# Rolling the pB pass into hardware loops on the tensor, vector and scalar engines, with the edge-payload pipeline re-indexed to match

A Trainium2 kernel in raw Bass, reviewed for correctness before it was run.

## The reference

~~~python
import numpy as np
import jax
import jax.numpy as jnp
def _softmax(x, axis=-1):
    return jax.nn.softmax(x, axis=axis)
def _gelu(x):
    return jax.nn.gelu(x, approximate=True)
def _silu(x):
    return jax.nn.silu(x)
def _sigmoid(x):
    return jax.nn.sigmoid(x)
def _layernorm(x, axis=-1, eps=1e-05):
    m = jnp.mean(x, axis=axis, keepdims=True)
    v = jnp.var(x, axis=axis, keepdims=True)
    return (x - m) / jnp.sqrt(v + eps)
def _scatter_add(tgt, idx, src, axis=0):
    return tgt.at[idx].add(src)
def _segment_sum(src, seg, n):
    return jax.ops.segment_sum(src, seg, n)
kernel_name = 'mk_gnn_preln_d4_gnn_r8_732382'
def setup_inputs(seed: int=0):
    np.random.seed(seed)
    _w = jnp.asarray
    def _rec_inputs():
        import jax
        import jax.numpy as jnp
        _gk = jax.random.key(seed)
        x = -0.000202 + 1 * jax.random.normal(jax.random.fold_in(_gk, 1), (6250, 128), jnp.float32)
        _s = jax.random.randint(jax.random.fold_in(_gk, 2), (100000,), 0, 6250, jnp.int32)
        _d = jax.random.randint(jax.random.fold_in(_gk, 3), (100000,), 0, 6250, jnp.int32)
        _loop = jnp.arange(6250, dtype=jnp.int32)
        src = jnp.concatenate([_s, _d, _loop])
        dst = jnp.concatenate([_d, _s, _loop])
        _o = jnp.argsort(dst, stable=True)
        src = src[_o]
        dst = dst[_o]
        edge_attr_64 = 0.000189758 + 1.00013 * jax.random.normal(jax.random.fold_in(_gk, 11), (206250, 64), jnp.float32)
        edge_weight = jax.random.uniform(jax.random.fold_in(_gk, 13), (206250,), jnp.float32, 0.0, 0.999998)
        return (x, src, dst, edge_attr_64, edge_weight)
    x, src, dst, edge_attr_64, edge_weight = _rec_inputs()
    def _L0_gnn_setup():
        import jax, jax.numpy as jnp
        import numpy as np
        N, E, D, H = (6250, 100000, 128, 4)
        DH = D // H
        BN_EPS = 1e-05
        key = jax.random.key(seed)
        ks = jax.random.split(key, 16)
        s = 0.02
        inp = {'x': jax.random.normal(ks[0], (N, D), dtype=jnp.float32), 'edge_index': jax.random.randint(ks[1], (2, E), 0, N, dtype=jnp.int64), 'Wk': jax.random.normal(ks[2], (D, D), dtype=jnp.float32) * s, 'bk': jnp.zeros((D,), jnp.float32), 'Wm': jax.random.normal(ks[3], (D, D), dtype=jnp.float32) * s, 'bm': jnp.zeros((D,), jnp.float32), 'Wq': jax.random.normal(ks[4], (D, D), dtype=jnp.float32) * s, 'bq': jnp.zeros((D,), jnp.float32), 'W1': jax.random.normal(ks[5], (D, D), dtype=jnp.float32) * s, 'b1': jnp.zeros((D,), jnp.float32), 'gamma': jnp.ones((D,), jnp.float32), 'beta': jnp.zeros((D,), jnp.float32), 'W2': jax.random.normal(ks[6], (D, D), dtype=jnp.float32) * s, 'b2': jnp.zeros((D,), jnp.float32)}
        return inp
    _L0_gnn_all = _L0_gnn_setup()
    _L0_gnn_in = {k: v for k, v in _L0_gnn_all.items() if k in ('Wk', 'bk', 'Wm', 'bm', 'Wq', 'bq', 'W1', 'b1', 'gamma', 'beta', 'W2', 'b2')}
    del _L0_gnn_all
    def _L1_gnn_setup():
        import jax, jax.numpy as jnp
        import numpy as np
        N_NODES = 6250
        N_EDGES = 100000
        IN_F = 128
        OUT_F = 128
        HEADS = 8
        HEAD_DIM = OUT_F // HEADS
        EDGE_F = 64
        key = jax.random.key(seed)
        ks = jax.random.split(key, 12)
        s = 0.05
        return {'node_features': jax.random.normal(ks[0], (N_NODES, IN_F), jnp.float32), 'edge_index': jax.random.randint(ks[1], (2, N_EDGES), 0, N_NODES, jnp.int32), 'edge_features': jax.random.normal(ks[2], (N_EDGES, EDGE_F), jnp.float32), 'Wq': jax.random.normal(ks[3], (IN_F, OUT_F), jnp.float32) * s, 'bq': jnp.zeros((OUT_F,), jnp.float32), 'Wk': jax.random.normal(ks[4], (IN_F, OUT_F), jnp.float32) * s, 'bk': jnp.zeros((OUT_F,), jnp.float32), 'Wv': jax.random.normal(ks[5], (IN_F, OUT_F), jnp.float32) * s, 'bv': jnp.zeros((OUT_F,), jnp.float32), 'We': jax.random.normal(ks[6], (EDGE_F, HEADS), jnp.float32) * s, 'be': jnp.zeros((HEADS,), jnp.float32), 'Wo': jax.random.normal(ks[7], (OUT_F, OUT_F), jnp.float32) * s, 'bo': jnp.zeros((OUT_F,), jnp.float32)}
    _L1_gnn_all = _L1_gnn_setup()
    _L1_gnn_in = {k: v for k, v in _L1_gnn_all.items() if k in ('Wq', 'bq', 'Wk', 'bk', 'Wv', 'bv', 'We', 'be', 'Wo', 'bo')}
    del _L1_gnn_all
    def _L2_gnn_setup():
        import jax, jax.numpy as jnp
        import numpy as np
        N_NODES = 6250
        N_EDGES = 100000
        IN_F = 128
        OUT_F = 32
        HEADS = 4
        NEG_SLOPE = 0.2
        EPS = 1e-10
        def _xavier(key, shape):
            fan_in, fan_out = (shape[-2], shape[-1])
            bound = float(np.sqrt(6.0 / (fan_in + fan_out)))
            return jax.random.uniform(key, shape, jnp.float32, -bound, bound)
        key = jax.random.key(seed)
        kx, ke, kw, ks, kd = jax.random.split(key, 5)
        x = jax.random.normal(kx, (N_NODES, IN_F), jnp.float32)
        edge_index = jax.random.randint(ke, (2, N_EDGES), 0, N_NODES, jnp.int32)
        W = _xavier(kw, (HEADS, IN_F, OUT_F))
        a_src = _xavier(ks, (HEADS, OUT_F, 1))
        a_dst = _xavier(kd, (HEADS, OUT_F, 1))
        return {'x': x, 'edge_index': edge_index, 'W': W, 'a_src': a_src, 'a_dst': a_dst}
    _L2_gnn_all = _L2_gnn_setup()
    _L2_gnn_in = {k: v for k, v in _L2_gnn_all.items() if k in ('W', 'a_src', 'a_dst')}
    del _L2_gnn_all
    def _L3_gnn_setup():
        import jax, jax.numpy as jnp
        import numpy as np
        N = 12500
        D = 128
        E = 75000
        key = jax.random.key(seed)
        k = jax.random.split(key, 7)
        x = jax.random.normal(k[0], (N, D), dtype=jnp.float32)
        edge_index = jax.random.randint(k[1], (2, E), 0, N, dtype=jnp.int32)
        edge_weight = jax.random.uniform(k[2], (E,), dtype=jnp.float32)
        s = 1.0 / np.sqrt(D)
        W1 = jax.random.uniform(k[3], (D, D), minval=-s, maxval=s, dtype=jnp.float32)
        b1 = jax.random.uniform(k[4], (D,), minval=-s, maxval=s, dtype=jnp.float32)
        W2 = jax.random.uniform(k[5], (D, D), minval=-s, maxval=s, dtype=jnp.float32)
        b2 = jax.random.uniform(k[6], (D,), minval=-s, maxval=s, dtype=jnp.float32)
        return {'x': x, 'edge_index': edge_index, 'edge_weight': edge_weight, 'W1': W1, 'b1': b1, 'W2': W2, 'b2': b2}
    _L3_gnn_all = _L3_gnn_setup()
    _L3_gnn_in = {k: v for k, v in _L3_gnn_all.items() if k in ('W1', 'b1', 'W2', 'b2')}
    del _L3_gnn_all
    return {'x': x, 'src': src, 'dst': dst, 'edge_attr_64': edge_attr_64, 'edge_weight': edge_weight, 'L0_gnn_Wk': _L0_gnn_in['Wk'], 'L0_gnn_bk': _L0_gnn_in['bk'], 'L0_gnn_Wm': _L0_gnn_in['Wm'], 'L0_gnn_bm': _L0_gnn_in['bm'], 'L0_gnn_Wq': _L0_gnn_in['Wq'], 'L0_gnn_bq': _L0_gnn_in['bq'], 'L0_gnn_W1': _L0_gnn_in['W1'], 'L0_gnn_b1': _L0_gnn_in['b1'], 'L0_gnn_gamma': _L0_gnn_in['gamma'], 'L0_gnn_beta': _L0_gnn_in['beta'], 'L0_gnn_W2': _L0_gnn_in['W2'], 'L0_gnn_b2': _L0_gnn_in['b2'], 'L1_gnn_Wq': _L1_gnn_in['Wq'], 'L1_gnn_bq': _L1_gnn_in['bq'], 'L1_gnn_Wk': _L1_gnn_in['Wk'], 'L1_gnn_bk': _L1_gnn_in['bk'], 'L1_gnn_Wv': _L1_gnn_in['Wv'], 'L1_gnn_bv': _L1_gnn_in['bv'], 'L1_gnn_We': _L1_gnn_in['We'], 'L1_gnn_be': _L1_gnn_in['be'], 'L1_gnn_Wo': _L1_gnn_in['Wo'], 'L1_gnn_bo': _L1_gnn_in['bo'], 'L2_gnn_W': _L2_gnn_in['W'], 'L2_gnn_a_src': _L2_gnn_in['a_src'], 'L2_gnn_a_dst': _L2_gnn_in['a_dst'], 'L3_gnn_W1': _L3_gnn_in['W1'], 'L3_gnn_b1': _L3_gnn_in['b1'], 'L3_gnn_W2': _L3_gnn_in['W2'], 'L3_gnn_b2': _L3_gnn_in['b2']}
def reference(x, src, dst, edge_attr_64, edge_weight, L0_gnn_Wk, L0_gnn_bk, L0_gnn_Wm, L0_gnn_bm, L0_gnn_Wq, L0_gnn_bq, L0_gnn_W1, L0_gnn_b1, L0_gnn_gamma, L0_gnn_beta, L0_gnn_W2, L0_gnn_b2, L1_gnn_Wq, L1_gnn_bq, L1_gnn_Wk, L1_gnn_bk, L1_gnn_Wv, L1_gnn_bv, L1_gnn_We, L1_gnn_be, L1_gnn_Wo, L1_gnn_bo, L2_gnn_W, L2_gnn_a_src, L2_gnn_a_dst, L3_gnn_W1, L3_gnn_b1, L3_gnn_W2, L3_gnn_b2):
    import jax
    import jax.numpy as jnp
    def _L0_gnn_ref(x, edge_index, Wk, bk, Wm, bm, Wq, bq, W1, b1, gamma, beta, W2, b2):
        import jax, jax.numpy as jnp
        import numpy as np
        N, E, D, H = (6250, 100000, 128, 4)
        DH = D // H
        BN_EPS = 1e-05
        src = edge_index[0]
        dst = edge_index[1]
        x_i = x[dst]
        x_j = x[src]
        key = (x_i @ Wk + bk).reshape(-1, H, DH)
        msg = (x_j @ Wm + bm).reshape(-1, H, DH)
        query = (x_j @ Wq + bq).reshape(-1, H, DH) / jnp.sqrt(jnp.float32(DH))
        scores = jnp.sum(query * key, axis=2)
        smax = jax.ops.segment_max(scores, src, num_segments=N)
        e = jnp.exp(scores - smax[src])
        ssum = jax.ops.segment_sum(e, src, num_segments=N)
        alpha = e / ssum[src]
        cnt = jax.ops.segment_sum(jnp.ones((scores.shape[0],), jnp.float32), src, num_segments=N)
        alpha = alpha * cnt[src][:, None]
        out_e = (msg * alpha[:, :, None]).reshape(-1, D)
        out = jax.ops.segment_sum(out_e, dst, num_segments=N)
        h = out @ W1 + b1
        mean = jnp.mean(h, axis=0)
        var = jnp.var(h, axis=0)
        h = (h - mean) * jax.lax.rsqrt(var + BN_EPS) * gamma + beta
        h = jax.nn.relu(h)
        return h @ W2 + b2
    def _L1_gnn_ref(node_features, edge_index, edge_features, Wq, bq, Wk, bk, Wv, bv, We, be, Wo, bo):
        import jax, jax.numpy as jnp
        import numpy as np
        N_NODES = 6250
        N_EDGES = 100000
        IN_F = 128
        OUT_F = 128
        HEADS = 8
        HEAD_DIM = OUT_F // HEADS
        EDGE_F = 64
        n_nodes = node_features.shape[0]
        scale = HEAD_DIM ** (-0.5)
        sources = edge_index[0]
        targets = edge_index[1]
        q = (node_features @ Wq + bq).reshape(n_nodes, HEADS, HEAD_DIM)
        k = (node_features @ Wk + bk).reshape(n_nodes, HEADS, HEAD_DIM)
        v = (node_features @ Wv + bv).reshape(n_nodes, HEADS, HEAD_DIM)
        q_t = q[targets]
        k_s = k[sources]
        v_s = v[sources]
        scores = jnp.sum(q_t * k_s, axis=-1) * scale + (edge_features @ We + be)
        max_s = jax.ops.segment_max(scores, targets, num_segments=n_nodes)
        e = jnp.exp(scores - max_s[targets])
        denom = jax.ops.segment_sum(e, targets, num_segments=n_nodes) + 1e-10
        probs = e / denom[targets]
        weighted = (probs[:, :, None] * v_s).reshape(scores.shape[0], -1)
        agg = jax.ops.segment_sum(weighted, targets, num_segments=n_nodes)
        return agg @ Wo + bo
    def _L2_gnn_ref(x, edge_index, W, a_src, a_dst):
        import jax, jax.numpy as jnp
        import numpy as np
        N_NODES = 6250
        N_EDGES = 100000
        IN_F = 128
        OUT_F = 32
        HEADS = 4
        NEG_SLOPE = 0.2
        EPS = 1e-10
        def _xavier(key, shape):
            fan_in, fan_out = (shape[-2], shape[-1])
            bound = float(np.sqrt(6.0 / (fan_in + fan_out)))
            return jax.random.uniform(key, shape, jnp.float32, -bound, bound)
        num_nodes = x.shape[0]
        h = jnp.einsum('ni,hio->nho', x, W)
        src, dst = (edge_index[0], edge_index[1])
        e_src = jnp.einsum('nho,ho->nh', h, a_src[..., 0])
        e_dst = jnp.einsum('nho,ho->nh', h, a_dst[..., 0])
        e = e_src[src] + e_dst[dst]
        e = jnp.where(e >= 0, e, NEG_SLOPE * e)
        seg_max = jax.ops.segment_max(e, dst, num_segments=num_nodes)
        e_max = jnp.maximum(seg_max, 0.0)
        exp_e = jnp.exp(e - e_max[dst])
        sum_exp = jax.ops.segment_sum(exp_e, dst, num_segments=num_nodes)
        alpha = exp_e / (sum_exp[dst] + EPS)
        weighted = alpha[..., None] * h[src]
        out = jax.ops.segment_sum(weighted, dst, num_segments=num_nodes)
        return out.reshape(num_nodes, -1)
    def _L3_gnn_ref(x, edge_index, edge_weight, W1, b1, W2, b2):
        import jax, jax.numpy as jnp
        import numpy as np
        N = 12500
        D = 128
        E = 75000
        row, col = (edge_index[0], edge_index[1])
        msgs = edge_weight[:, None] * x[row]
        agg = jax.ops.segment_sum(msgs, col, num_segments=x.shape[0])
        h = (agg + x) @ W1.T + b1 + agg * x @ W2.T + b2
        out = jax.nn.leaky_relu(h, negative_slope=0.2)
        return out
    edge_index = jnp.stack([src, dst])
    h = jnp.maximum(_layernorm(x, axis=-1), 0.0)
    x = x + _L0_gnn_ref(h, edge_index, L0_gnn_Wk, L0_gnn_bk, L0_gnn_Wm, L0_gnn_bm, L0_gnn_Wq, L0_gnn_bq, L0_gnn_W1, L0_gnn_b1, L0_gnn_gamma, L0_gnn_beta, L0_gnn_W2, L0_gnn_b2)
    h = jnp.maximum(_layernorm(x, axis=-1), 0.0)
    x = x + _L1_gnn_ref(h, edge_index, edge_attr_64, L1_gnn_Wq, L1_gnn_bq, L1_gnn_Wk, L1_gnn_bk, L1_gnn_Wv, L1_gnn_bv, L1_gnn_We, L1_gnn_be, L1_gnn_Wo, L1_gnn_bo)
    h = jnp.maximum(_layernorm(x, axis=-1), 0.0)
    x = x + _L2_gnn_ref(h, edge_index, L2_gnn_W, L2_gnn_a_src, L2_gnn_a_dst)
    h = jnp.maximum(_layernorm(x, axis=-1), 0.0)
    x = x + _L3_gnn_ref(h, edge_index, edge_weight, L3_gnn_W1, L3_gnn_b1, L3_gnn_W2, L3_gnn_b2)
    return x
_drawn_inputs = setup_inputs
def setup_inputs(seed=0):
    import zlib
    import numpy as np
    out = dict(_drawn_inputs(seed))
    spreads = {'L0_gnn_bk': (0.0, 0.8),
     'L0_gnn_bm': (0.0, 0.1),
     'L0_gnn_bq': (0.0, 0.8),
     'L0_gnn_b1': (0.0, 0.8),
     'L0_gnn_gamma': (1.0, 0.2),
     'L0_gnn_beta': (0.0, 0.385),
     'L0_gnn_b2': (0.0, 0.1),
     'L1_gnn_bq': (0.0, 0.8),
     'L1_gnn_bk': (0.0, 0.8),
     'L1_gnn_bv': (0.0, 0.1),
     'L1_gnn_be': (0.0, 0.8),
     'L1_gnn_bo': (0.0, 0.1)}
    factors = {'edge_attr_64': 5.735,
     'L0_gnn_Wk': 6.784,
     'L0_gnn_Wq': 8.0,
     'L1_gnn_Wq': 8.0,
     'L1_gnn_Wk': 8.0,
     'L1_gnn_We': 5.81,
     'L3_gnn_b1': 6.355,
     'L3_gnn_b2': 6.156}
    for name, (base, spread) in spreads.items():
        noise = np.random.default_rng([zlib.crc32(name.encode()), seed]).standard_normal(out[name].shape)
        drawn = base * np.exp(spread * noise) if base else spread * noise
        out[name] = jnp.asarray(drawn.astype(out[name].dtype))
    for name, factor in factors.items():
        out[name] = (out[name] * factor).astype(out[name].dtype)
    return out
~~~

## The kernel before

This version passed the check below.

Parts that the change does not touch are left out, as marked.

~~~python
from contextlib import ExitStack
import concourse.bass as bass
from concourse import mybir
F32 = mybir.dt.float32
I32 = mybir.dt.int32
I16 = mybir.dt.int16
BF16 = mybir.dt.bfloat16
ALU = mybir.AluOpType
ACT = mybir.ActivationFunctionType
AX = mybir.AxisListType
P = 128
N, D, E = 6250, 128, 206250
EF = 64
BPG = 4
NG = -(-N // (P * BPG))
NB = NG * BPG
NPAD = NB * P
GN = BPG * P
T = 1612
EP = P * T
K = 13
IT = T // K
assert EP >= E and T % (2 * K) == 0
PADN = 6271
assert N <= PADN < NPAD
NN = PADN // P + 1
C = 2048
LOGC, LOGP = 11, 7
KE = 2 * K
NPAY = EP // (P * KE)
PW = 16
PG = 5
PT = -(-(KE // 2) // PG)
KP = 2 * PG * PT
WE_AT = 16 * (PG - 1)
BIG = 1.0e30
H0, H1, H2 = 4, 8, 4
EPS = 1e-5
# ... lines 39 to 60 left out
def graph_layers_kernel(nc, A, out):
    with ExitStack() as ctx:
        def sb(name, shape, dt=F32):
            return ctx.enter_context(nc.sbuf_tensor(name, shape, dt))
        sems = {}
        def S(name):
            if name not in sems:
                sems[name] = ctx.enter_context(nc.semaphore(name))
# ... lines 69 to 75 left out
        def dram(name, shape, dt=F32):
            return nc.dram_tensor(name, shape, dt).ap()
        psB = ctx.enter_context(nc.psum_tensor("psB", [P, 4, 512], F32))
        psR = ctx.enter_context(nc.psum_tensor("psR", [P, 4, 512], F32))
# ... lines 80 to 84 left out
        HEADS_AT = 136 * (K + 1)
# ... lines 86 to 120 left out
        WS = 264
# ... lines 122 to 131 left out
        WORK = 14900
# ... lines 133 to 143 left out
        FM = 136
# ... lines 145 to 156 left out
        NEAR_K = WORK - NN * D
        NEAR_Q = NEAR_K - NN * D
# ... lines 159 to 164 left out
        X = region[:, 0:C]
        Y = region[:, C:2 * C]
        eid_i = region[:, 2 * C:3 * C].bitcast(I32)
        HT = T // 2
# ... lines 169 to 272 left out
        PB = Pass("pB", H0, 0, True, k0_t, q0_t, qxb_t, 12)
        PA = Pass("pA", H0, 32, False, qm0_t, k0_t, qxa_t, D)
# ... lines 275 to 295 left out
        SCATTER = [16 * nb_like(NG + 1 & ~1), 16 * nb_like(NG | 1)]
# ... lines 297 to 303 left out
        def constants_pool(g):
            g.memset(ident[:, :], 0.0).then_inc(S("c_fill"), 1)
            g.memset(before[:, :], 1.0).then_inc(S("c_fill"), 1)
            g.memset(after[:, :], 1.0).then_inc(S("c_fill"), 1)
            g.memset(ones[:, :], 1.0).then_inc(S("consts"), 1)
# ... lines 309 to 325 left out
        CONSTS = 10
        ZERO_ROWS = EP // (4 * P)
        ZERO_FIRST, ZERO_BETWEEN = 104, 5
        NZEROS = 1 + 2 + NG
# ... lines 330 to 376 left out
        DUMMIES = 23
# ... lines 378 to 424 left out
        NLOADS = 6 + 6 + 3 + 3 + 3 + 2 + 1 + 6
        NDUMMY = 5
# ... lines 427 to 449 left out
        def flag_pe(pe):
            pe.wait_ge(S("keys_made"), 2)
            nc.tensor.matmul(psC[:, 0:1], ones[:, :], flag_f[:, 0:1], start=True, stop=True).then_inc(S("pe_made"), 1)
        def flag_dve(v):
            q = line(v)
# ... lines 455 to 472 left out
        SORT_STEPS = sum(4 + 2 * (k - 1) for k in range(1, LOGC))
# ... lines 474 to 480 left out
        SORT_TURNS = 2 * len(turn_steps)
        SORTED_AT = Y
# ... lines 483 to 573 left out
        def sort_act(act, o, lp):
            for back in range(2):
                turn = 2 * (lp - 1) + back
                for h in range(2):
                    act.wait_ge(S("sort_turns"), o * SORT_TURNS + 2 * turn + (2 if back and lp == 1 else h + 1))
                    if back:
                        to, a = turn_quarter(uppers, 2 + h), turn_quarter(sum_ps, 2 + h)
# ... lines 581 to 608 left out
        PER = 2 * BPG
# ... lines 610 to 660 left out
        def proj_pe(pe, nm, w, ncol, g):
# ... lines 662 to 664 left out
            for j in range(nb(g)):
                ins = nc.tensor.matmul(psB[:, j, 0:ncol], hT[:, 1, j * P:(j + 1) * P], w, start=True, stop=True)
            ins.then_inc(S("proj_mm"), 1)
        def proj_act(act, nm, g):
# ... lines 669 to 707 left out
        BEFORE_GROUP = {7: 1, 9: 2, 12: 3}
# ... lines 709 to 733 left out
        def proj0_sort_pe(pe):
            pe.wait_ge(S("act_made"), 2 * NB + 5)
            for g in range(NG):
# ... lines 737 to 739 left out
                for j in range(BPG):
                    ins = nc.tensor.transpose(psB[:, 3, j * P:(j + 1) * P], hst[:, j, :], ident[:, :])
                ins.then_inc(S("tr0"), 1)
                if g:
                    pe.wait_ge(S("tab0"), g)
                for k, b in ((0, 1), (1, 0), (2, 2)):
                    nc.tensor.matmul(psB[:, b, :], ones[0:1, :], bcat0[0:1, k * D:(k + 1) * D].unsqueeze(1).to_broadcast([1, BPG, D]), start=True, stop=False)
                pe.wait_ge(S("ht0"), g + 1)
                for j in range(BPG):
                    for k, b in ((0, 1), (1, 0), (2, 2)):
                        ins = nc.tensor.matmul(psB[:, b, j * P:(j + 1) * P], hT[:, 0, j * P:(j + 1) * P], wcat0[:, k * D:(k + 1) * D],
                                               start=False, stop=j == BPG - 1)
                ins.then_inc(S("mm0"), 1)
            for lp in range(len(BEFORE_GROUP) + 1, LOGP + 1):
# ... lines 754 to 766 left out
        SCATTERED = ["j1", "j2"]
# ... lines 768 to 780 left out
        PAD_COL, PAD_ROW = E % T, E // T // 32 * 32
        DST_STEPS = 8 + NN
        DST_IN = [len(range(r, NN, 4)) for r in range(4)]
        def dst_act(act, again):
# ... lines 785 to 801 left out
            if not again:
                act.wait_ge(S("consts"), CONSTS)
            did(nc.scalar.mul(diag2[:, 0, :], ident[:, :], segf[1][:, 0:1]))
            do(nc.scalar.mul(diag2[:, 1, :], ident[:, :], segf[1][:, T - 1:T]))
            act.wait_ge(S("dst_rows"), again + 1)
            do(nc.scalar.copy(end_rows[1][:, :], psB[:, 0, 0:2 * P]))
# ... lines 808 to 815 left out
        def dst_pe(pe, again):
            pe.wait_ge(S("dst_steps"), again * DST_STEPS + 5)
            if not again:
                pe.wait_ge(S("consts"), CONSTS)
            nc.tensor.matmul(psB[:, 0, 0:2 * P], ones[:, :], diag2[:, :, :].rearrange("p a b -> p (a b)"), start=True, stop=True).then_inc(S("dst_rows"), 1)
        def dst_pool(g_, again):
            g_.wait_ge(S("keys_made"), 1)
# ... lines 823 to 855 left out
        PARTS = [0, 4, 12, 28, 44, NN]
        ROWS_LEAD = 2
        DST_AT = 3
# ... lines 859 to 863 left out
        def src_pe(pe):
            pe.wait_ge(S("tables_made"), 1)
            nc.tensor.matmul(psC[:, 0:2 * P], ones[:, :], diag2[:, :, :].rearrange("p a b -> p (a b)"), start=True, stop=True).then_inc(S("ends_rows"), 1)
            for g in range(NG):
                a, z = g * BPG, g * BPG + nb(g)
                pe.wait_ge(S("nt_cum"), g + 1 + (g > DST_AT))
                nc.tensor.matmul(psD[:, a:z], down1[:, :], nt_c[0][:, a + 1:z + 1], start=True, stop=False)
                nc.tensor.matmul(psD[:, a:z], wrap1[:, :], nt_c[0][:, a:z], start=False, stop=True).then_inc(S("nt_prev"), 1)
                if g == DST_AT:
                    pe.wait_ge(S("nt_cum"), g + 2)
                    nc.tensor.matmul(psA[:, 0:NN], down1[:, :], nt_c[1][:, 1:NN + 1], start=True, stop=False)
                    nc.tensor.matmul(psA[:, 0:NN], wrap1[:, :], nt_c[1][:, 0:NN], start=False, stop=True).then_inc(S("nt_prev"), 1)
        def src_act(act):
            for j in range(NN):
# ... lines 878 to 882 left out
        def src_pool(g_):
            proj0_wait(g_)
            g_.wait_ge(S("keyrow_out"), 48)
            chunk = 0
            for g in range(NG + ROWS_LEAD):
                if g < NG:
                    for j in range(g * BPG, g * BPG + nb(g)):
                        if j == PARTS[chunk]:
                            chunk += 1
                            g_.wait_ge(S("tables_made"), 2 + chunk)
                        if j >= 5:
                            g_.wait_ge(S("nt_counted"), 2 * NN + j - 4)
# ... lines 895 to 903 left out
        def spread_dst_pool(g_):
            g_.wait_ge(S("zeroed_a"), 16 * (IT // 2))
            for j in range(NN):
                g_.indirect_dma_start(qxa_t, bass.IndirectOffsetOnAxis(ap=spos[1][:, j:j + 1], axis=0), near_qk[:, 1, j, :], None).then_inc(S("spread_out"), 16)
        def ends_up_to_dve(v, q, o, a, z):
# ... lines 909 to 911 left out
            v.sem_inc(S("nt_cum"), 1)
        def begins_dve(v, q, o, a, z, before):
            cum = nt_c[o][:, a + 1:z + 1]
            has, t, none = nt_f[:, 0, a:z], nt_f[:, 1, a:z], nt_f[:, 2, a:z]
            q.did(nc.vector.tensor_tensor(has, cum, before, ALU.is_gt))
            q.do(nc.vector.tensor_tensor(t, before, none, ALU.subtract))
            q.do(nc.vector.tensor_tensor(t, t, has, ALU.mult))
            q.do(nc.vector.tensor_tensor(spos[o][:, a:z], t, none, ALU.add))
# ... lines 920 to 923 left out
        def src_dve(v):
# ... lines 925 to 934 left out
            for h in range(2):
                q.did(nc.vector.tensor_scalar(diag2[:, h, :], ident[:, :], ends_f[:, h:h + 1], None, ALU.mult))
            q.wait()
            v.sem_inc(S("tables_made"), 1)
# ... lines 939 to 974 left out
        def masks_dve(v, q, o):
            seg, first, last = segf[o], end_rows[o][:, 0:P], end_rows[o][:, P:2 * P]
            q.do(nc.vector.tensor_scalar(same, seg, seg[:, 0:1], None, ALU.is_equal))
            q.do(nc.vector.tensor_reduce(mcar[:, 0:1], same, AX.X, ALU.add))
            q.do(nc.vector.scalar_tensor_tensor(out=mcar[:, 1:2], in0=nid[:, 0:1], scalar=float(T), in1=mcar[:, 0:1], op0=ALU.mult, op1=ALU.add))
            q.did(nc.vector.tensor_scalar(patch_i[o][:, :], mcar[:, 1:2], -1.0, None, ALU.add))
            q.did(nc.vector.tensor_tensor(same[:, 1:T], seg[:, 1:T], seg[:, 0:T - 1], ALU.is_equal))
            q.did(nc.vector.scalar_tensor_tensor(out=contT[o][:, :], in0=first, scalar=seg[:, T - 1:T], in1=after[:, :],
                                                 op0=ALU.is_equal, op1=ALU.mult))
            q.do(nc.vector.scalar_tensor_tensor(out=bias2[o][:, :], in0=last, scalar=seg[:, 0:1], in1=before[:, :],
                                                op0=ALU.is_equal, op1=ALU.mult))
            q.do(nc.vector.tensor_reduce(same[:, 0:1], bias2[o][:, :], AX.X, ALU.max))
            q.did(nc.vector.tensor_scalar(restart[o][:, :, 1:K + 1], same.rearrange("p (n t) -> p n t", t=K), BIG, -BIG, ALU.mult, ALU.add))
            q.do(nc.vector.tensor_scalar(bias2[o][:, :], bias2[o][:, :], BIG, -BIG, ALU.mult, ALU.add))
        def payload_in(sp, c):
# ... lines 990 to 992 left out
            r0 = c * (P * KE)
            if isinstance(c, int) and c == NPAY - 1:
                left = E - c * P * KE
                w = left // KE
                parts = [(0, w // 16 * 16, KE), (w // 16 * 16, w, KE), (w, w + 1, left - w * KE)]
            else:
                parts = [(0, P, KE)]
            for j, (a, z, k) in enumerate(parts):
                done = S(f"attr_in{b}") if j == len(parts) - 1 else S("attr_part")
                if j and j == len(parts) - 1:
                    sp.wait_ge(S("attr_part"), 16 * 3 * j)
                r, n = r0 + a * KE, (z - a) * k
                sp.dma_start(attrs[b][a:z, 0:k, :], A["edge_attr_64"][bass.ds(r, n), :].rearrange("(p t) w -> p t w", t=k)).then_inc(done, 16)
                sp.dma_start(pcol_i[b][a:z, 0:k], A["src"][bass.ds(r, n)].rearrange("(p t) -> p t", t=k)).then_inc(done, 16)
                sp.dma_start(pcol_f[b][a:z, 0:k], A["edge_weight"][bass.ds(r, n)].rearrange("(p t) -> p t", t=k)).then_inc(done, 16)
        def payload_out(sp, c):
            sp.wait_ge(S("pay_made"), c + 1)
            for t in (pay_dram, paya_dram):
                sp.dma_start(t[bass.ds(c * (P * KE), P * KE), :].rearrange("(p t) w -> p (t w)", t=KE), pays[c % 2][:, 0:KE, :].rearrange("p t w -> p (t w)")).then_inc(S(f"pay_out{c % 2}"), 16)
        PAY_AT = KE // 2 * P
        pay_ps = sum_ps[:, PAY_AT:PAY_AT + PT * P].rearrange("p (k r) -> p k r", r=P)
        def payload_pe(pe):
            def back(c):
                pe.wait_ge(S("pay_copied"), 2 * c + 2)
                for k in range(PT):
                    ins = nc.tensor.transpose(pay_ps[:, k, :], payT[:, k, :], ident[:, :])
                ins.then_inc(S("pay_mm"), 1)
            pe.wait_ge(*PB.on("prep", 3))
            for c in range(NPAY):
                if c:
                    back(c - 1)
                pe.wait_ge(S(f"attr_in{c % 2}"), c // 2 * 48 + 48)
                for u in range(KE // 2):
                    ins = nc.tensor.transpose(sum_ps[:, u * P:(u + 1) * P],
                                              attrs[c % 2][:, 2 * u:2 * u + 2, :].rearrange("p a w -> p (a w)"), ident[:, :])
                ins.then_inc(S("attr_tr"), 1)
                pe.wait_ge(S("pay_copied"), 2 * c + 1)
                if c:
                    pe.wait_ge(S("pay_made"), c)
                for g in range(PG):
                    n = len(range(g, KE // 2, PG))
                    ins = nc.tensor.matmul(pay_ps[:, 0:n, :], we_wide[:, WE_AT - 16 * g:WE_AT - 16 * g + P], attrT[:, g:KE // 2:PG, :],
                                           start=g == 0, stop=g == PG - 1)
                ins.then_inc(S("pay_mm"), 1)
            back(NPAY - 1)
        def payload_turn_act(act, c):
            act.wait_ge(S("pay_mm"), 2 * c + 1)
            nc.scalar.activation(payT, pay_ps, ACT.Identity, bias=be_col[:, 0:1]).then_inc(S("pay_copied"), 1)
        def payload_act(act, c):
            if c < NPAY:
                act.wait_ge(S("attr_tr"), c + 1)
            if c:
                act.wait_ge(S("pay_mm"), 2 * c)
                nc.scalar.copy(pays[(c - 1) % 2][:, :, 2:10].rearrange("p (k t) w -> p k t w", k=PT),
                               pay_ps[:, :, 0:16 * PG].rearrange("p k (t w) -> p k t w", w=8)).then_inc(S("pay_made"), 1)
                act.wait_ge(S("pay_made"), c)
            if c == NPAY:
                return
            b = c % 2
            nc.scalar.copy(attrT[:, :, :].rearrange("p a b -> p (a b)"), sum_ps[:, 0:PAY_AT])\
              .then_inc(S("pay_copied"), 1)
            if c > 1:
                act.wait_ge(S(f"pay_out{b}"), c // 2 * 32)
            nc.scalar.copy(pays[b][:, 0:KE, 0:1].rearrange("p t w -> p (t w)"), pcol_i[b][:, :]).then_inc(S("pay_cols"), 1)
            nc.scalar.copy(pays[b][:, 0:KE, 1:2].rearrange("p t w -> p (t w)"), pcol_f[b][:, :]).then_inc(S("pay_cols"), 1)
            act.wait_ge(S("pay_cols"), c * 2 + 2)
            act.sem_inc(S("attr_free"), 1)
        def paysort_pool(g_):
            for b in range(2):
                g_.wait_ge(S(f"pay_out{b}"), 16 * NPAY)
            with g_.Fori(0, IT // 2) as i:
                for b in range(2):
                    g_.wait_ge(S(f"paya_out{b}"), i * 16 + 16)
                    g_.wait_ge(S(f"paya_cols{b}"), i * 2 + 1)
                    g_.sem_inc(S("pool_go"), 1)
                    g_.tensor_copy(ix_s[b][:, :], oth_i[1][:, bass.ds(i * (2 * K) + b * K, K)]).then_inc(S(f"paya_ix{b}"), 1)
                    g_.wait_ge(S(f"paya_ix{b}"), i + 1)
                    g_.sem_inc(S("pool_go"), 1)
                    for k in range(K):
                        g_.indirect_dma_start(pay[b][:, k, :], None, pay_dram, bass.IndirectOffsetOnAxis(ap=ix_s[b][:, k:k + 1], axis=0))\
                          .then_inc(S(f"paya_in{b}"), 16)
        def paysort_dve(v):
            for b in range(2):
                v.sem_inc(S(f"paya_cols{b}"), 1)
            with v.Fori(0, IT // 2) as i:
                for b in range(2):
                    v.wait_ge(S(f"paya_in{b}"), i * (16 * K) + 16 * K)
# ... lines 1080 to 1082 left out
            for b in range(2):
                v.wait_ge(S(f"paya_cols{b}"), IT + 1)
        def weights_sp(sp):
            sp.wait_ge(S("ew_padded"), 1)
            edges_in(sp, (("edge_weight", ew),), S("ew_in"))
        def paysort_sp(sp):
            for b in range(2):
                sp.sem_inc(S(f"paya_out{b}"), 16)
            with sp.Fori(0, IT // 2) as i:
                for b in range(2):
                    sp.wait_ge(S(f"paya_in{b}"), i * (16 * K) + 16 * K)
                    sp.dma_start(paya_dram.rearrange("(p t) w -> p t w", t=T)[:, bass.ds(i * (2 * K) + b * K, K), :],
                                 pay[b][:, :, :]).then_inc(S(f"paya_out{b}"), 16)
            for b in range(2):
                sp.wait_ge(S(f"paya_out{b}"), 16 * (IT // 2) + 16)
        def gathered_rows(q):
            return rows_3 if q is P3 else rows_s
        def pass_pool(g_, q):
# ... lines 1101 to 1104 left out
            if q.near is not None:
                g_.indirect_dma_start(head[:, 0:q.HF], None, q.tabd, bass.IndirectOffsetOnAxis(ap=head_i[q.o][:, 0:1], axis=0)).then_inc(q.s("head_in"), 16)
            with g_.Fori(0, IT // 2) as i:
                for b in range(2):
                    g_.wait_ge(*q.on(f"free{b}", i + 1))
# ... lines 1110 to 1126 left out
        def decay_at(q, b):
            return q.abig if q is PB or q is P3 and b else q.bv
        def terms(q):
            return f_by_t(q.bv if q is PB else sum_ps, q.F)
        def pass_dve(v, q):
# ... lines 1132 to 1135 left out
            bvh = bvv.rearrange("p (h j) t -> p h j t", h=H)
            p0 = Seq(v, q.s("prep"), q.base("prep"))
            if q in (PB, PA):
                v.wait_ge(S("spread_out"), (16, 32)[q.o] * NN)
# ... lines 1140 to 1147 left out
            def hold_rows(n):
                v.wait_ge(*q.on("made", n * q.made + q.made))
                m = HF * (K + 1)
                nc.vector.tensor_tensor_scan(near_ps[:, 0:m], near_ps[:, 0:m], q.zt[:, 0:m], 0.0, ALU.mult, ALU.add).then_inc(q.s("held"), 1)
            def half(i, b, last):
                c = Seq(v, q.s("steps"), q.base("steps") + b * q.steps, i, 2 * q.steps)
                t0 = i * (2 * K) + b * K
# ... lines 1155 to 1212 left out
                if q.soft or q is PA:
                    c.wait()
                    v.sem_inc(q.s("arg"), 1)
                    if not last:
                        hold_rows(n + 1)
                    elif q.early:
# ... lines 1219 to 1224 left out
                    carried()
                    c.did(nc.vector.tensor_tensor(bvv[:, :, 1:K + 1].rearrange("p f t -> p t f"), rs[:, :, 0:D],
                                                  w.unsqueeze(2).to_broadcast([P, K, D]), ALU.mult))
                elif q is PA:
                    c.do(nc.vector.tensor_tensor(w, w, rs[:, :, 2 * D + H:2 * D + 2 * H].rearrange("p t h -> p h t"), ALU.mult))
                    c.did(nc.vector.tensor_tensor(bvh[:, :, :, 1:K + 1].rearrange("p h j t -> p t h j"), rs[:, :, D:2 * D].rearrange("p t (h j) -> p t h j", h=H),
                                                  w.rearrange("p h t -> p t h").unsqueeze(3).to_broadcast([P, K, H, 32]), ALU.mult))
                elif dh:
                    off = D if q is P1 else 0
                    c.did(nc.vector.tensor_tensor(bvh[:, :, 0:dh, 1:K + 1].rearrange("p h j t -> p t h j"), rs[:, :, off:off + D].rearrange("p t (h j) -> p t h j", h=H),
                                                  w.rearrange("p h t -> p t h").unsqueeze(3).to_broadcast([P, K, H, dh]), ALU.mult))
                if q is not PB:
                    leave()
                c.wait()
                if not q.soft:
                    v.wait_ge(*q.on("laid", n + 1))
                c.do(nc.vector.tensor_tensor_scan(q.st[:, 0:F * (K + 1)], decay_at(q, b)[:, 0:F * (K + 1)], summed[:, 0:F * (K + 1)], 0.0, ALU.mult, ALU.add))
                v.sem_inc(q.s("scanned"), 1)
                assert c.k == q.steps, (q.name, c.k, q.steps)
            if q.near is not None:
                hold_rows(0)
            for i in range(IT // 2 - 1):
                for b in range(2):
                    half(i, b, False)
            for b in range(2):
                half(IT // 2 - 1, b, b == 1)
        def near_rows_act(act, q, i, b):
            n = i * 2 + b
            if not (isinstance(i, int) and i == 0 and b == 0):
                act.wait_ge(*q.on("held", n))
            act.wait_ge(*q.on(f"near_in{b}", i * 16 + 16))
            nc.scalar.copy(f_by_t(q.zt, q.HF)[:, :, 1:K + 1].rearrange("p f t -> p t f"), rows_d[b][:, :, :].rearrange("p t w -> p (t w)")[:, 0:K * q.HF].rearrange("p (t f) -> p t f", f=q.HF))\
              .then_inc(q.s("made"), 1)
        def near_start_act(act, q, i, b):
            n = i * 2 + b
            if isinstance(i, int) and i == 0 and b == 0:
                act.wait_ge(*q.on("head_in", 16))
                nc.scalar.copy(f_by_t(q.zt, q.HF)[:, :, 0:1], head[:, 0:q.HF].unsqueeze(2)).then_inc(q.s("made"), 1)
            else:
                act.wait_ge(*q.on("dotted", n))
                nc.scalar.copy(f_by_t(q.zt, q.HF)[:, :, 0:1], f_by_t(near_ps, q.HF)[:, :, K:K + 1]).then_inc(q.s("made"), 1)
            act.wait_ge(*q.on("made", n * 3 + 2))
            nc.scalar.activation(f_by_t(near_ps, q.HF), restart[q.o][:, bass.ds(n, 1), :].to_broadcast([P, q.HF, K + 1]), ACT.Exp).then_inc(q.s("made"), 1)
        def plain_decay_act(act, q, i, b):
            n = i * 2 + b
            return nc.scalar.activation(f_by_t(decay_at(q, b), q.F), restart[q.o][:, bass.ds(n, 1), :].to_broadcast([P, q.F, K + 1]), ACT.Exp)
        def restarts_act(act, q, n):
            nc.scalar.copy(heads(rst, q)[:, :, 1:K + 1], restart[q.o][:, bass.ds(n, 1), 1:K + 1].to_broadcast([P, q.H, K])).then_inc(q.own("restarts"), 1)
        def next_rows_act(act, q, i, b):
            nc.scalar.copy(ix_s[b][:, :], oth_i[q.o][:, bass.ds(i * (2 * K) + b * K + 2 * K, K)]).then_inc(q.own(f"next{b}"), 1)
        def weighted_act(act, q, i, b):
            nc.scalar.copy(weights_at(q, b), cnt[:, bass.ds(i * (2 * K) + b * K, K)]).then_inc(q.s("made"), 1)
            plain_decay_act(act, q, i, b).then_inc(q.s("made"), 1)
        def pass_act(act, q):
            H, dh, F, W = q.H, q.dh, q.F, q.W
            act.sem_inc(q.s("laid"), 1)
            act.sem_inc(q.s("carried"), 1)
            act.wait_ge(*q.on("prep", 3))
            bvh = terms(q).rearrange("p (h j) t -> p h j t", h=H)
            stv = f_by_t(q.st, F)
            def two(i, last):
                for b in range(2):
                    n = i * 2 + b
                    final = last and b
                    if q.near is not None and q is not PB and not final:
                        near_start_act(act, q, i + b, 1 - b)
                    if q is P1 and not last:
                        next_rows_act(act, q, i, b)
                    if q.soft or q is PA:
                        act.wait_ge(*q.on("arg", n + 1))
                    if q.soft:
                        if dh:
                            nc.scalar.activation(weights_at(q, b), heads(ww, q), ACT.Exp)
                        nc.scalar.activation(bvh[:, :, dh, 1:K + 1], heads(ww, q), ACT.Exp)
                        nc.scalar.activation(f_by_t(decay_at(q, b), F).rearrange("p (h j) t -> p h j t", h=H),
                                             heads(dd, q).unsqueeze(2).to_broadcast([P, H, dh + 1, K + 1]), ACT.Exp).then_inc(q.s("decay"), 1)
                    elif q is PA:
                        nc.scalar.activation(weights_at(q, b), heads(ww, q), ACT.Exp)
                        plain_decay_act(act, q, i, b).then_inc(q.s("decay"), 1)
                    elif not final:
                        weighted_act(act, q, i + b, 1 - b)
                    if q is PB and not final:
                        near_start_act(act, q, i + b, 1 - b)
                    if q is P1 and not final:
                        restarts_act(act, q, n + 1)
                    if q.near is not None and not last:
                        near_rows_act(act, q, i + 1, b)
                    if q is PB:
                        (payload_turn_act if b else payload_act)(act, i)
                    act.wait_ge(*q.on("scanned", n + 1))
                    act.wait_ge(*q.on(f"sent{b}", i * 16 + 16))
                    pr = q.psrow[b][:, 0:K * W].rearrange("p (t w) -> p t w", w=W)
                    if q is P1:
                        nc.scalar.copy(head_rows(q)[:, :, 0:1], heads(m_ext, q)[:, :, K:K + 1])
                    nc.scalar.copy(bvh.rearrange("p h j t -> p (h j) t")[:, :, 0:1], stv[:, :, K:K + 1]).then_inc(q.s("carried"), 1)
                    ins = nc.scalar.copy(pr[:, :, 0:F], stv[:, :, 1:K + 1].rearrange("p f t -> p t f"))
                    if q.soft:
                        ins = nc.scalar.copy(pr[:, :, F:F + H], heads(m_ext, q)[:, :, 1:K + 1].rearrange("p h t -> p t h"))
                    if q is PB:
                        ins = nc.scalar.copy(pr[:, :, F + H:F + H + 1].rearrange("p t w -> p (t w)"), cnt[:, bass.ds(i * (2 * K) + b * K, K)])
                    ins.then_inc(q.s("laid"), 1)
                    act.wait_ge(*q.on("laid", n + 2))
                    act.sem_inc(q.s(f"laid{b}"), 1)
            if q is P1:
                for b in range(2):
                    act.sem_inc(q.own(f"next{b}"), 1)
                nc.scalar.copy(head_rows(q)[:, :, 0:1], heads(m_ext, q)[:, :, K:K + 1]).then_inc(q.own("restarts"), 1)
                restarts_act(act, q, 0)
            if q.near is not None:
                near_rows_act(act, q, 0, 0)
                near_start_act(act, q, 0, 0)
                near_rows_act(act, q, 0, 1)
            else:
                weighted_act(act, q, 0, 0)
            for i in range(IT // 2 - 1):
                two(i, False)
            two(IT // 2 - 1, True)
            if q is PB:
                payload_act(act, NPAY)
        def pass_store(sp, q, i, b):
            sp.wait_ge(*q.on(f"laid{b}", i + 1))
            sp.dma_start(q.ps[0:EP, :].rearrange("(p t) w -> p (t w)", t=T)[:, bass.ds(i * (2 * K * q.W) + b * K * q.W, K * q.W)],
                         q.psrow[b][:, 0:K * q.W]).then_inc(q.s(f"sent{b}"), 16)
        def bias_load(sp, n, b):
            sp.dma_start(pay[b][:, :, :].rearrange("p t w -> p (t w)"),
                         paya_dram.rearrange("(p t) w -> p (t w)", t=T)[:, bass.ds(n * (2 * K * PW) + b * K * PW, K * PW)])\
              .then_inc(S(f"bias_in{b}"), 16)
        def near_load(sp, q, i, b):
            sp.dma_start(rows_d[b][:, :, :].rearrange("p t w -> p (t w)")[:, 0:K * q.HF],
                         q.near[0:EP, :].rearrange("(p t) w -> p (t w)", t=T)[:, bass.ds(i * (2 * K * q.HF) + b * K * q.HF, K * q.HF)]).then_inc(q.s(f"near_in{b}"), 16)
        def pass_sp(sp, q):
            for b in range(2):
                sp.sem_inc(q.s(f"sent{b}"), 16)
            if q.near is not None:
                for nm in q.started:
                    sp.wait_ge(S(nm[0]), nm[1])
            for b in range(2):
                if q.near is not None:
                    near_load(sp, q, 0, b)
                if q is P1:
                    bias_load(sp, 0, b)
            def two(i, last):
                if q is PB:
                    zeros_chunk_sp(sp, i)
                for b in range(2):
                    if not last and q.near is not None:
                        sp.wait_ge(*q.on("made", i * 6 + (3 * b + 1)))
                        near_load(sp, q, i + 1, b)
                    if not last and q is P1:
                        sp.wait_ge(S(f"bias_used{b}"), i + 1)
                        bias_load(sp, i + 1, b)
                    if q is PB and not b and i + 2 < NPAY:
                        payload_in(sp, i + 2)
                    if q is PB and b and i:
                        payload_out(sp, i - 1)
                    pass_store(sp, q, i, b)
                if q is PB and last:
                    payload_out(sp, i)
            if q is PB:
                payload_in(sp, 0)
                payload_in(sp, 1)
            peeled = 2 if q is PB else 1
            for i in range(IT // 2 - peeled):
                two(i, False)
            for i in range(IT // 2 - peeled, IT // 2):
                two(i, i == IT // 2 - 1)
        def maxima_dve(v, q, c):
            dw = q.dwide[:, 0:q.H * P].rearrange("p (h r) -> p h r", h=q.H)
            c.do(nc.vector.tensor_tensor(dw, ident[:, :].unsqueeze(1).to_broadcast([P, q.H, P]),
                                         heads(m_ext, q)[:, :, K:K + 1].to_broadcast([P, q.H, P]), ALU.mult))
            v.sem_inc(q.s("carry_dve"), 1)
        def carry_dve(v, q):
# ... lines 1397 to 1399 left out
            if not q.early:
                v.wait_ge(*q.on("laid", IT + 1))
            c.do(nc.vector.tensor_copy(cst[:, 0:F].unsqueeze(2), stv[:, :, K:K + 1]))
            if q is PB:
# ... lines 1404 to 1441 left out
        def carry_pool(g_, q):
            for b in range(2):
                g_.wait_ge(*q.on(f"sent{b}", 16 * (IT // 2) + 16))
            at = bass.IndirectOffsetOnAxis(ap=patch_i[q.o][:, 0:1], axis=0)
            g_.indirect_dma_start(prow[:, 0:q.W], None, q.ps, at).then_inc(q.s("prow_in"), 16)
            g_.wait_ge(*q.on("patched", 1))
            g_.indirect_dma_start(q.ps, at, prow[:, 0:q.W], None).then_inc(q.s("prow_out"), 16)
        def carry_pe(pe, q):
            H, dh, F = q.H, q.dh, q.F
            pe.wait_ge(*q.on("carry_dve", 1))
            if not q.soft:
                nc.tensor.matmul(psD[:, 0:F], contT[q.o][:, :], cst[:, 0:F], start=True, stop=True).then_inc(q.s("carry_pe"), 1)
                return
            for a in range(0, H * P, 512):
                ins = nc.tensor.matmul(q.maxima_ps[:, a:a + 512], ones[:, :], q.dwide[:, a:a + 512], start=True, stop=True)
            ins.then_inc(q.s("carry_pe"), 1)
            pe.wait_ge(*q.on("carry_act", 1))
            for h in range(H):
                ins = nc.tensor.transpose(q.turned_ps[:, h * P:(h + 1) * P], q.wwide[:, h * P:(h + 1) * P], ident[:, :])
            ins.then_inc(q.s("carry_pe"), 1)
            pe.wait_ge(*q.on("carry_act", 2))
            for h in range(H):
                f = slice(h * (dh + 1), (h + 1) * (dh + 1))
                ins = nc.tensor.matmul(psD[:, f], q.dwide[:, h * P:(h + 1) * P], cst[:, f], start=True, stop=True)
            if q is PB:
                ins = nc.tensor.matmul(psD[:, F:F + 1], contT[q.o][:, :], cst[:, F:F + 1], start=True, stop=True)
            ins.then_inc(q.s("carry_pe"), 1)
        def carry_act(act, q):
# ... lines 1470 to 1548 left out
        def end0_pe(pe):
            for g in range(NG):
# ... lines 1551 to 1553 left out
                for j in range(nb(g)):
                    ins = nc.tensor.transpose(psA[:, j * P:(j + 1) * P], ends(PA)[:, g * BPG + j, :], ident[:, :])
                ins.then_inc(S("e0_tr"), 1)
                pe.wait_ge(S("e0_at"), g + 1)
                if g:
                    pe.wait_ge(S("e0_hid"), g)
                nc.tensor.matmul(psD[:, 0:nb(g) * P], w1_0[:, :], hT[:, 0, 0:nb(g) * P], start=True, stop=True).then_inc(S("e0_w1"), 1)
            def second(g):
                pe.wait_ge(S("e0_relu"), g + 1)
                if g:
                    pe.wait_ge(S("e0_added"), g)
                for j in range(nb(g)):
                    ins = nc.tensor.matmul(psC[:, j * P:(j + 1) * P], hT[:, 0, j * P:(j + 1) * P], w2_0[:, :], start=True, stop=True)
                ins.then_inc(S("e0_mm"), 1)
            pe.sem_inc(S("proj_tr"), 1)
# ... lines 1569 to 1640 left out
        def end1_pe(pe):
            def turn(g):
                pe.wait_ge(S("e1_steps"), g * 3 + 3)
                for j in range(nb(g)):
                    ins = nc.tensor.transpose(psD[:, j * P:(j + 1) * P], vals[:, j, :], ident[:, :])
                ins.then_inc(S("end_tr"), 1)
            def product(g):
# ... lines 1648 to 1650 left out
                for j in range(nb(g)):
                    ins = nc.tensor.matmul(psC[:, j * P:(j + 1) * P], hT[:, 0, j * P:(j + 1) * P], wo_1[:, :], start=True, stop=True)
                ins.then_inc(S("end_mm"), 1)
            pe.sem_inc(S("end_tr"), 1)
# ... lines 1655 to 1676 left out
        def weights3_pe(pe):
            pe.wait_ge(S("loaded"), 16 * NLOADS)
            pe.wait_ge(S("consts"), CONSTS)
            for j in range(2):
                ins = nc.tensor.transpose(psA[:, j * P:(j + 1) * P], w3raw[:, j, :], ident[:, :])
            ins.then_inc(S("pe_made"), 1)
            pe.wait_ge(S("act_made"), 2 * NB + 3)
# ... lines 1684 to 1748 left out
        def _(sp):
# ... lines 1750 to 1761 left out
            for b in range(2):
                sp.wait_ge(S(f"pay_out{b}"), 16 * NPAY)
            with sp.If(unsorted(sp) > 0):
                paysort_sp(sp)
# ... lines 1766 to 1881 left out
_INS = ["x", "src", "dst", "edge_attr_64", "edge_weight",
# ... lines 1883 to 1886 left out
def kernel(**inputs):
# ... lines 1888 to 1893 left out
    for name in _INS:
        a = _np.ascontiguousarray(inputs[name])
        arrays[f"in_{name}_dram"] = a
        args[name] = nc.dram_tensor(f"in_{name}_dram", a.shape, _mybir.dt.from_np(a.dtype), kind="ExternalInput").ap()
    out = nc.dram_tensor("out_0_dram", (N, D), F32, kind="ExternalOutput").ap()
# ... lines 1899 to 1902 left out
~~~

## The change

The pB pass and the edge-payload pipeline that runs beside it were fully unrolled in Python, 62 trips on each of three engines. The change turns most of those trips into `Fori` loops to shrink the instruction streams. Payload chunks alternate between two buffers, so the scalar and tensor loops advance two chunks per trip: the buffer index stays a Python constant, and the loop variable gives the semaphore thresholds and dynamic slices. First and last trips that need special handling stay peeled, and the payload write-back becomes its own helper, `payload_back_act`.

~~~diff
--- before.py
+++ after.py
@@ -1012,48 +1012,52 @@
         PAY_AT = KE // 2 * P
         pay_ps = sum_ps[:, PAY_AT:PAY_AT + PT * P].rearrange("p (k r) -> p k r", r=P)
         def payload_pe(pe):
             def back(c):
-                pe.wait_ge(S("pay_copied"), 2 * c + 2)
+                pe.wait_ge(S("pay_copied"), c * 2 + 2)
                 for k in range(PT):
                     ins = nc.tensor.transpose(pay_ps[:, k, :], payT[:, k, :], ident[:, :])
                 ins.then_inc(S("pay_mm"), 1)
-            pe.wait_ge(*PB.on("prep", 3))
-            for c in range(NPAY):
-                if c:
+            def chunk(c, b, before):
+                first = isinstance(c, int) and c == 0
+                if not first:
                     back(c - 1)
-                pe.wait_ge(S(f"attr_in{c % 2}"), c // 2 * 48 + 48)
+                pe.wait_ge(S(f"attr_in{b}"), before * 48 + 48)
                 for u in range(KE // 2):
                     ins = nc.tensor.transpose(sum_ps[:, u * P:(u + 1) * P],
-                                              attrs[c % 2][:, 2 * u:2 * u + 2, :].rearrange("p a w -> p (a w)"), ident[:, :])
+                                              attrs[b][:, 2 * u:2 * u + 2, :].rearrange("p a w -> p (a w)"), ident[:, :])
                 ins.then_inc(S("attr_tr"), 1)
-                pe.wait_ge(S("pay_copied"), 2 * c + 1)
-                if c:
+                pe.wait_ge(S("pay_copied"), c * 2 + 1)
+                if not first:
                     pe.wait_ge(S("pay_made"), c)
                 for g in range(PG):
                     n = len(range(g, KE // 2, PG))
                     ins = nc.tensor.matmul(pay_ps[:, 0:n, :], we_wide[:, WE_AT - 16 * g:WE_AT - 16 * g + P], attrT[:, g:KE // 2:PG, :],
                                            start=g == 0, stop=g == PG - 1)
                 ins.then_inc(S("pay_mm"), 1)
+            pe.wait_ge(*PB.on("prep", 3))
+            for b in range(2):
+                chunk(b, b, 0)
+            with pe.Fori(1, NPAY // 2) as j:
+                for b in range(2):
+                    chunk(j * 2 + b, b, j)
             back(NPAY - 1)
         def payload_turn_act(act, c):
-            act.wait_ge(S("pay_mm"), 2 * c + 1)
+            act.wait_ge(S("pay_mm"), c * 2 + 1)
             nc.scalar.activation(payT, pay_ps, ACT.Identity, bias=be_col[:, 0:1]).then_inc(S("pay_copied"), 1)
-        def payload_act(act, c):
-            if c < NPAY:
-                act.wait_ge(S("attr_tr"), c + 1)
-            if c:
-                act.wait_ge(S("pay_mm"), 2 * c)
-                nc.scalar.copy(pays[(c - 1) % 2][:, :, 2:10].rearrange("p (k t) w -> p k t w", k=PT),
-                               pay_ps[:, :, 0:16 * PG].rearrange("p k (t w) -> p k t w", w=8)).then_inc(S("pay_made"), 1)
-                act.wait_ge(S("pay_made"), c)
-            if c == NPAY:
-                return
-            b = c % 2
+        def payload_back_act(act, c, b):
+            act.wait_ge(S("pay_mm"), c * 2)
+            nc.scalar.copy(pays[1 - b][:, :, 2:10].rearrange("p (k t) w -> p k t w", k=PT),
+                           pay_ps[:, :, 0:16 * PG].rearrange("p k (t w) -> p k t w", w=8)).then_inc(S("pay_made"), 1)
+            act.wait_ge(S("pay_made"), c)
+        def payload_act(act, c, b, before):
+            act.wait_ge(S("attr_tr"), c + 1)
+            if not (isinstance(c, int) and c == 0):
+                payload_back_act(act, c, b)
             nc.scalar.copy(attrT[:, :, :].rearrange("p a b -> p (a b)"), sum_ps[:, 0:PAY_AT])\
               .then_inc(S("pay_copied"), 1)
-            if c > 1:
-                act.wait_ge(S(f"pay_out{b}"), c // 2 * 32)
+            if not (isinstance(before, int) and before == 0):
+                act.wait_ge(S(f"pay_out{b}"), before * 32)
             nc.scalar.copy(pays[b][:, 0:KE, 0:1].rearrange("p t w -> p (t w)"), pcol_i[b][:, :]).then_inc(S("pay_cols"), 1)
             nc.scalar.copy(pays[b][:, 0:KE, 1:2].rearrange("p t w -> p (t w)"), pcol_f[b][:, :]).then_inc(S("pay_cols"), 1)
             act.wait_ge(S("pay_cols"), c * 2 + 2)
             act.sem_inc(S("attr_free"), 1)
@@ -1242,11 +1246,16 @@
                 v.sem_inc(q.s("scanned"), 1)
                 assert c.k == q.steps, (q.name, c.k, q.steps)
             if q.near is not None:
                 hold_rows(0)
-            for i in range(IT // 2 - 1):
-                for b in range(2):
-                    half(i, b, False)
+            if q is PB:
+                with v.Fori(0, IT // 2 - 1) as i:
+                    for b in range(2):
+                        half(i, b, False)
+            else:
+                for i in range(IT // 2 - 1):
+                    for b in range(2):
+                        half(i, b, False)
             for b in range(2):
                 half(IT // 2 - 1, b, b == 1)
         def near_rows_act(act, q, i, b):
             n = i * 2 + b
@@ -1281,9 +1290,9 @@
             act.sem_inc(q.s("carried"), 1)
             act.wait_ge(*q.on("prep", 3))
             bvh = terms(q).rearrange("p (h j) t -> p h j t", h=H)
             stv = f_by_t(q.st, F)
-            def two(i, last):
+            def two(i, last, j=0, u=0):
                 for b in range(2):
                     n = i * 2 + b
                     final = last and b
                     if q.near is not None and q is not PB and not final:
@@ -1309,9 +1318,12 @@
                         restarts_act(act, q, n + 1)
                     if q.near is not None and not last:
                         near_rows_act(act, q, i + 1, b)
                     if q is PB:
-                        (payload_turn_act if b else payload_act)(act, i)
+                        if b:
+                            payload_turn_act(act, i)
+                        else:
+                            payload_act(act, i, u, j)
                     act.wait_ge(*q.on("scanned", n + 1))
                     act.wait_ge(*q.on(f"sent{b}", i * 16 + 16))
                     pr = q.psrow[b][:, 0:K * W].rearrange("p (t w) -> p t w", w=W)
                     if q is P1:
@@ -1335,13 +1347,21 @@
                 near_start_act(act, q, 0, 0)
                 near_rows_act(act, q, 0, 1)
             else:
                 weighted_act(act, q, 0, 0)
-            for i in range(IT // 2 - 1):
-                two(i, False)
-            two(IT // 2 - 1, True)
             if q is PB:
-                payload_act(act, NPAY)
+                for u in range(2):
+                    two(u, False, 0, u)
+                with act.Fori(1, IT // 4 - 1) as j:
+                    for u in range(2):
+                        two(j * 2 + u, False, j, u)
+                for u in range(2):
+                    two(IT // 2 - 2 + u, u == 1, IT // 4 - 1, u)
+                payload_back_act(act, NPAY, 0)
+            else:
+                for i in range(IT // 2 - 1):
+                    two(i, False)
+                two(IT // 2 - 1, True)
         def pass_store(sp, q, i, b):
             sp.wait_ge(*q.on(f"laid{b}", i + 1))
             sp.dma_start(q.ps[0:EP, :].rearrange("(p t) w -> p (t w)", t=T)[:, bass.ds(i * (2 * K * q.W) + b * K * q.W, K * q.W)],
                          q.psrow[b][:, 0:K * q.W]).then_inc(q.s(f"sent{b}"), 16)
~~~

## The check

The check is the build for the chip, then a run in the instruction-level simulator with its race detector on. The run must end, and the outputs must be finite and agree with the reference within bounds. The ways it can end:

A. it passes
B. a data race: two accesses to the same memory (SBUF, PSUM or DRAM) that nothing orders, a PSUM bank conflict among them
C. a semaphore race: a wait that different increments can meet, or an increment or clear that is not ordered with a wait and can change what the wait sees
D. deadlock or hang: instructions wait on each other for ever, whether the build finds the cycle, the simulator stops, or the run times out
E. NaN or inf turns up in an output or on the way
F. wrong values: finite, but they differ from the reference by more than the check allows
G. a read of memory that was never written or still holds another tile's data, or an access out of bounds
H. the build refuses the kernel: no space, an operand or instruction that the hardware rules do not allow, or a check of the builder such as low-precision accumulation
I. the chip stops the program with an error

## The review, before the run

The change should issue the same instructions with the same wait values, so the review checks that equivalence. T=1612, K=13 and KE=26 give IT=124, IT//2=62, NPAY=62 and IT//4=31.

**Trip coverage.**
- PE: `chunk(0,0,0)` and `chunk(1,1,0)`, then `Fori(1, 31)` gives c=2..61, then `back(61)`. All 62 chunks are covered.
- ACT: i=0 and 1 are peeled, `Fori(1, 30)` gives 2..59, and the tail gives 60 and 61. `last` is true only at 61 (`u == 1`).
- DVE: `Fori(0, 61)` gives 0..60, then the old peeled trip 61.

**Buffer parity.** The old index was `c % 2`. Now u equals i % 2 everywhere, including the tail, because 60 is even. The old `pays[(c - 1) % 2]` becomes `pays[1 - b]`. The closing `payload_back_act(act, NPAY, 0)` picks `pays[1]`, which is 61 % 2.

**Thresholds.**
- `attr_in{b}`: `before * 48 + 48` with before=c//2. At c=61 this is 30*48+48=1488, as before.
- `pay_out{b}`: `before * 32` is skipped only for the integer 0, so for c=0 and 1, matching the old `c > 1`. At c=60 it is 960: thirty earlier chunks of that buffer, two DMAs of 16 each.
- `pay_copied`: the attrT copy makes 2c+1 and the turn makes 2c+2. PE waits for exactly these values.
- `pay_mm`: the products make 2c+1 and `back(c)` makes 2c+2. `payload_back_act` at c waits for 2c, which is `back(c-1)`.
- `pay_cols` (2c+2), `pay_made` (c) and `attr_free` are unchanged.

**PSUM bank sharing.** PAY_AT=1664 and PT=3, so `pay_ps` spans columns 1664..2047. It shares the fourth bank with the u=12 transpose at 1536..1663. PE writes that transpose after `back(c-1)`, so ACT must not read `pay_ps` until the transposes finish. `act.wait_ge(S("attr_tr"), c + 1)` still precedes `payload_back_act`, so no collision opens. PE's products wait for `pay_copied` and `pay_made` before overwriting. The final write-back has no later transpose.

**Deadlock.** Each engine keeps its order of waits and increments. The SP stream, which is still unrolled, is untouched.

**First-trip cases.** `near_start_act` and `near_rows_act` test for an integer i of 0 and b of 0. Those calls remain before the loop with literal zeros. Inside `two` the arguments are `(i + b, 1 - b)` and `(i + 1, b)`, which never name trip 0, half 0. DVE starts its loop at 0. The visible scheme supports this: `laid`, `carried` and `sent` are pre-incremented so that the first half needs no exception.

**Dynamic operands.** `restart[...]` is sliced with `bass.ds(n, 1)`. The largest n in the ACT loop is (59+1)*2=120, below 124. `cnt` reaches at most 59*26+13+13=1560, within 1612. Loop-driven waits already work on Pool in `pass_pool`, and loop-driven waits and slices already build on Pool, DVE and SP in `paysort_*`. `2 * c` was rewritten as `c * 2`, the form those loops use.

**Numerics and initialisation.** Operands, dtypes and `start`/`stop` flags are the same.

**Least trusted place.** The elided body of `half` deserves the least trust. It now receives a loop expression where it used to receive an integer, so a Python test on `i` there would break. Its `Seq(..., i, 2 * q.steps)`, `t0 = i * (2 * K) + b * K` and peeled last trip all read as written for a loop variable. Second is register use: the ACT body holds four half-trips with many distinct wait and slice expressions. `c - 1` on a loop expression is a smaller builder risk.

A 85%, B 2%, C 2%, D 3%, E 0.3%, F 2%, G 0.5%, H 5%, I 0.2%.

Forecast: A

## The result

The version passed the check. It also gave the right result on a Trainium2 chip.

## Which parts matter

Each of these was run through the same check:

- the change without its part at lines 1016 to 1016 (from `pe.wait_ge(S("pay_copied"), 2 * c + 2)`) of the kernel before: passed the check

## Why

The pass fits a change that issues the same waits and instructions with the trip number supplied differently. With T=1612 and K=13, IT//2 and NPAY are both 62 and IT//4 is 31. The riskiest places hold as follows.

**Trip coverage.** PE runs chunks 0 and 1, then `with pe.Fori(1, NPAY // 2) as j:` for 2 to 61, then `back(NPAY - 1)`. ACT runs trips 0 and 1, then `with act.Fori(1, IT // 4 - 1) as j:` for 2 to 59, then 60 and 61. This needs IT//2 to be even. The printed assert requires T to be a multiple of 2K, which does not ensure that; the constants do.

**First trip.** `if not (isinstance(c, int) and c == 0):` can only recognise a Python integer, so chunk 0 must stay outside the loop. Had the ACT loop started at 0 (not run), `payload_back_act` would have run for chunk 0. Its `act.wait_ge(S("pay_mm"), c * 2)` would be a wait for 0. It would read `pay_ps` before any product and add an extra `pay_made`. The test in `near_start_act` stays sound in the same way: its trip 0, half 0 call is a literal before the loop.

**Buffer choice.** Inside the loop u is a Python constant, and c has the parity of u because c is `j * 2 + u`. The write-back uses `pays[1 - b]`, which is the old `(c - 1) % 2`. The last call, `payload_back_act(act, NPAY, 0)`, reaches `pays[1]`, the buffer of chunk 61. Passing 1 there (not run) would have written chunk 61's columns into `pays[0]`.

**Buffer reuse.** `act.wait_ge(S(f"pay_out{b}"), before * 32)` counts two stores of 16 for each earlier chunk of that buffer. At chunk 60 it is 30 × 32 = 960, the old value. PE's `before * 48 + 48` at chunk 61 is 1488, also the old value.

**PSUM.** The last attribute transpose ends at column 1663 and `pay_ps` begins at 1664, so both lie in columns 1536 to 2047. If `sum_ps` starts on a bank boundary, that is one bank.
- In `payload_act`, `act.wait_ge(S("attr_tr"), c + 1)` still precedes ACT's write-back read of `pay_ps`. The closing write-back has no such wait of its own; its `pay_mm` wait is met after the last attribute transpose.
- PE's products wait for `pay_copied` and `pay_made`, and its next transposes follow `back(c)`, which waits for `c * 2 + 2`.
- Moving the write-back ahead of the `attr_tr` wait (not run) would let ACT read that bank while PE transposes into it.

**Operand order in the expression.** The run with line 1016 left as `2 * c + 2` also passed. In `back`, called with `c - 1` on a loop expression, either order of multiplication therefore works, and the rewrite there is not what makes the version pass.

**Not settled.** Much of `half` is left out, so its use of a loop value is confirmed by the pass and the chip run, not by reading. No run isolates the three loops from one another, and none measures speed or code size.

## On a chip

This version also gave the right result on a Trainium2 chip, so the simulator pass was borne out there. The check already counts a PSUM bank conflict that nothing orders as a failure, and the chip run agrees with it: nothing shows two engines on one PSUM bank and quadrant at the same time. The Trainium skill, on its page "PSUM — Partial Sum Buffer", says such overlap raises an error and mostly spoils the colliding reads.

## The review in hindsight

The forecast was right. The deciding step was the comparison of the thresholds and buffer indices with their old forms, with some worked out at the first trips or the tail, for example "At c=60 it is 960: thirty earlier chunks of that buffer". The next most useful was the bank check, which noted that `act.wait_ge(S("attr_tr"), c + 1)` "still precedes `payload_back_act`".

The review called the body of `half` its least trusted place and left a chance for the builder. That was fair, since most of that body is left out. It listed `c - 1` on a loop expression as a smaller risk, and the pass closed it.

Two small gaps remain. The review called `c * 2` "the form those loops use" without saying whether the other order would work; the run with line 1016 unchanged shows that it does in `back`. It also used the evenness of 60 for buffer parity without noting that no printed assert guards an even IT//2.

## What to carry to other kernels

When an unrolled loop is rolled up, compare each wait value and buffer index with its old form at the first peeled trip, the first and last loop trips and the tail. Look for special cases that test for a Python integer: a loop variable may not satisfy them, so keep those trips outside the loop. When a helper is split out, check that the waits before it still come first, above all where two engines share a PSUM bank.
